# A change to a kernel

A Trainium2 kernel in raw Bass. Each change is traced through the code before it is run; then its result is given, and at the end why.

## The inputs

The reference program's inputs, by name, type and shape:

~~~text
L0_attn_x: float32 [2, 2048, 256]
L0_attn_Wq: float32 [256, 2048]
L0_attn_Wk: float32 [256, 2048]
L0_attn_Wv: float32 [256, 2048]
L0_attn_Wo: float32 [2048, 256]
L0_attn_betas: float32 [1, 16, 1, 128]
L0_ffn_gate_w: float32 [32, 256]
L0_ffn_gate_bias: float32 [32]
L0_ffn_w1: float32 [32, 256, 128]
L0_ffn_w2: float32 [32, 128, 256]
L0_ffn_w3: float32 [32, 256, 128]
L0_ffn_shared_gate: float32 [256, 256]
L0_ffn_shared_up: float32 [256, 256]
L0_ffn_shared_down: float32 [256, 256]
~~~

## The kernel

This version passes the check below. Parts that the changes do not touch are left out, as marked.

~~~python
import concourse.bass as bass
from concourse import mybir
from contextlib import ExitStack
fp32 = mybir.dt.float32
fp32r = mybir.dt.float32r
u32 = mybir.dt.uint32
i32 = mybir.dt.int32
ALU = mybir.AluOpType
ACT = mybir.ActivationFunctionType
AX = mybir.AxisListType
B, S, D = 2, 2048, 256
H, DK = 16, 128
SEG = 64
BLK = 2 * SEG
NBLK = S // BLK
NC = D // 128
HG = 2
NG = H // HG
T = HG * B
ZC = DK + 1
E, F, FS = 32, 128, 256
GR, GE = 4, 8
TOPK = 4
N = B * S
PIECES = H
QR = SEG // PIECES
CAP = 2 * (256 * TOPK // E)
ROW = D + E
QUART = N // 4
ZEROINGS = 64
SENT = -3.4028234663852886e38
BIG = 3.4028234663852886e38
LN_EPS = 1e-5
RSQRT_MAGIC = 1597463007.0
MASKED = -1e30
KSCALE = 1.0 / (DK ** 0.5)
def stand_alone(eng, noted):
    eng.sem_inc(noted, 1)
def link_on(eng, sem, base, noted=None):
    count = [0]
    def link(ins, alone=False):
        count[0] += 1
        ins.then_inc(sem, 1)
        eng.wait_ge(sem, base + count[0])
        if alone:
            stand_alone(eng, noted)
    return link
def attention(nc, ctx, io, scratch):
    def sb(name, shape, dt=fp32):
        return ctx.enter_context(nc.sbuf_tensor(name, shape, dt))
    def sem(name):
        return ctx.enter_context(nc.semaphore(name))
    w_hi = sb("w_hi", [128, NG, 3, NC, HG * DK], fp32r)
    w_lo = sb("w_lo", [128, NG, 3, NC, HG * DK], fp32r)
    w_in = sb("w_in", [128, 3, NC, HG * DK])
    wo = sb("wo", [128, H, D])
# ... lines 57 to 114 left out
    def bank(name):
        return ctx.enter_context(nc.psum_tensor(name, [128, 512], fp32))
# ... lines 117 to 120 left out
    names = ("w_arrived w_hi_done w_lo_done wo_arrived bt_arrived bt_ready ident_ready "
# ... lines 122 to 124 left out
             "q_raw q_exp q_min q_sig k_raw k_exp k_min k_sig k_placed v_ready ksig_ready "
             "s_masked s_max s_shifted s_exp s_sum s_inv p_half p_ready pt_ready cs_ready att_ready "
             "x1_ready x1_normed x1_stored x1t_mm x1t_ready x1t_stored lg_mm lg_exp "
             "row_stored pickt_mm pickv_ready pickv_stored ln1_step ln2_step gate_step "
             "bt_step dve_noted pool_noted").split()
    s = {n: sem(n) for n in names}
# ... lines 131 to 136 left out
    SROWS = [slice(0, SEG), slice(SEG, BLK)]
    OTHER = [slice(SEG, BLK), slice(0, SEG)]
    GATE_STEPS, PICK_STEP, STATS_STEPS, NEWTONS = 20, 15, 5, 3
    LN_STEPS = STATS_STEPS + 3 * NEWTONS
    ZEROED = 16 * (ZEROINGS + 1)
    def blocks(eng, body):
        body(0, True, False)
        with eng.Fori(1, NBLK - 1) as blk:
            body(blk, False, False)
        body(NBLK - 1, False, True)
    block = ctx.enter_context(nc.Block())
    @block.sync
    def _(sp):
# ... lines 150 to 163 left out
        sp.dma_start(gbias[:, :, :], io["gate_bias"].unsqueeze(0).unsqueeze(0)
                     .to_broadcast([128, B, E])).then_inc(s["gb_arrived"], 16)
        def body(blk, first, last):
            if not last:
                sp.wait_ge(s["xt_mm"], blk + 1)
                nxt = x_blocks[bass.ds(blk + 1, 1)] if not first else x_blocks[1:2]
                sp.dma_start(x_in[:, :, :], nxt.rearrange("n p b d -> p (n b) d")
                             ).then_inc(s["x_arrived"], 16)
            if first:
                for g in range(2, NG):
                    load_w(g)
            else:
# ... lines 176 to 178 left out
                sp.wait_ge(s["zero_ready"], 1)
                y_flat = scratch["y_flat"]
                with sp.Fori(0, ZEROINGS) as a:
                    sp.dma_start(y_flat[bass.ds(a, 1), :, :].rearrange("a p n -> p (a n)"),
                                 zero[:, 0:y_flat.shape[2]]).then_inc(s["zeroed"], 16)
                sp.dma_start(scratch["rows"][N:N + CAP, :].rearrange("n d -> (n d)").rearrange(
                    "(p m) -> p m", p=128), zero).then_inc(s["zeroed"], 16)
            else:
                store_rest(blk)
        def load_res(blk):
            if isinstance(blk, int) and blk == 0:
                sp.wait_ge(s["gwt_mm"], 1)
            cur = (x_blocks[blk:blk + 1] if isinstance(blk, int) else x_blocks[bass.ds(blk, 1)])
            cur = cur.rearrange("n p b d -> p (n b) d")
            sp.dma_start(x_res[:, :, :], cur).then_inc(s["xres_arrived"], 16)
        def at(ap, blk):
            return ap[blk - 1:blk] if isinstance(blk, int) else ap[bass.ds(blk - 1, 1)]
        def store_x1(blk):
            sp.wait_ge(s["x1_ready"], blk)
            sp.dma_start(at(scratch["x1"], blk).rearrange("n p d -> p (n d)"),
                         x1[:, :, :].rearrange("p b d -> p (b d)")).then_inc(s["x1_stored"], 16)
        def store_rest(blk):
            sp.wait_ge(s["x1t_ready"], blk)
            sp.dma_start(at(scratch["x1t"], blk).rearrange("n p d -> p (n d)"),
                         x1t[:, :, :, :].rearrange("p c b t -> p (c b t)")
                         ).then_inc(s["x1t_stored"], 16)
            sp.wait_ge(s["gate_step"], GATE_STEPS * blk)
            rows = scratch["rows"][0:N, :].rearrange("(b n p) d -> n p b d", b=B, p=BLK)
            rows = at(rows, blk).rearrange("n p b d -> p (n b) d")
            sp.dma_start(rows, xrow[:, :, :]).then_inc(s["row_stored"], 16)
            sp.wait_ge(s["pickv_ready"], blk)
            picks = scratch["picks"].rearrange("e (b n t) -> n e b t", b=B, t=BLK)
            sp.dma_start(at(picks, blk).rearrange("n e b t -> e (n b) t"), pickv[:, :, :]
                         ).then_inc(s["pickv_stored"], 16)
        blocks(sp, body)
        store_x1(NBLK)
        store_rest(NBLK)
        sp.wait_ge(s["zeroed"], ZEROED)
        sp.wait_ge(s["x1_stored"], 16 * NBLK)
        sp.wait_ge(s["x1t_stored"], 16 * NBLK)
        sp.wait_ge(s["row_stored"], 16 * NBLK)
        sp.wait_ge(s["pickv_stored"], 16 * NBLK)
    @block.gpsimd
    def _(pool):
        nc.gpsimd.memset(ident[:, :], 0.0).then_inc(s["ident_ready"], 1)
        pool.wait_ge(s["ident_ready"], 1)
        nc.gpsimd.affine_select(out=ident[:, :], in_=ident[:, :], compare_op=ALU.not_equal,
                                fill=1.0, base=0, pattern=[[-1, 128]], channel_multiplier=1
                                ).then_inc(s["ident_ready"], 1)
        nc.gpsimd.memset(by_piece[:, :], 0.0).then_inc(s["ident_ready"], 1)
        nc.gpsimd.memset(by_piece_swapped[:, :], 0.0).then_inc(s["ident_ready"], 1)
        pool.wait_ge(s["ident_ready"], 4)
        for m, base, seg_step in ((by_piece, 0, -SEG), (by_piece_swapped, -SEG, SEG)):
            nc.gpsimd.affine_select(out=m[:, :], in_=m[:, :],
                                    compare_op=ALU.not_equal, fill=1.0, base=base,
                                    pattern=[[-1, PIECES], [seg_step, 2], [-PIECES, QR]],
                                    channel_multiplier=1).then_inc(s["ident_ready"], 1)
        pool.wait_ge(s["ident_ready"], 6)
        nc.gpsimd.memset(mask[:, :], 0.0).then_inc(s["const_ready"], 1)
        pool.wait_ge(s["const_ready"], 1)
        for half in range(2):
            rows = slice(SEG * half, SEG * half + SEG)
            nc.gpsimd.affine_select(out=mask[rows, :], in_=mask[rows, :], compare_op=ALU.is_ge,
                                    fill=MASKED, base=0, pattern=[[-1, SEG]],
                                    channel_multiplier=1).then_inc(s["const_ready"], 1)
            pool.wait_ge(s["const_ready"], 2 + half)
        nc.gpsimd.memset(pd[:, :, :], 0.0).then_inc(s["const_ready"], 1)
        nc.gpsimd.iota(desc[:, :, :], pattern=[[-S, B], [-1, BLK]], base=N, channel_multiplier=0,
                       allow_small_or_imprecise_dtypes=True).then_inc(s["desc_ready"], 1)
        pool.wait_ge(s["const_ready"], 4)
        def step(n, first=False):
            pool.wait_ge(s["s_max"], n + 1)
            nc.gpsimd.tensor_tensor(sm[:, :, :], sm[:, :, :],
                                    smx[:, :].unsqueeze(2).to_broadcast([128, T, SEG]),
                                    ALU.subtract).then_inc(s["s_shifted"], 1)
            pool.wait_ge(s["s_inv"], n + 1)
            if not first:
                pool.wait_ge(s["pt_mm"], n)
            for seg in range(2):
                r = SROWS[seg]
                if seg:
                    pool.wait_ge(s["p_half"], n + 1)
                ins = nc.gpsimd.tensor_tensor(pd[r, :, r], sm[r, :, :],
                                              sinv[r, :].unsqueeze(2).to_broadcast([SEG, T, SEG]),
                                              ALU.mult
                                              ).then_inc(s[("p_half", "p_ready")[seg]], 1)
            pool.wait_ge(s["p_ready"], n + 1)
        step(0, True)
        with pool.Fori(1, NBLK * NG) as n:
            step(n)
    @block.scalar
    def _(act):
        act.dma_start(betas, io["betas"].rearrange("a h b d -> (a h b) d")
                      ).then_inc(s["bt_arrived"], 16)
        def split_hi(g):
            act.wait_ge(s["w_arrived"], 48 * (g + 1))
            nc.scalar.activation(w_hi[:, g, :, :, :], w_in[:, :, :, :], ACT.Copy
                                 ).then_inc(s["w_hi_done"], 1)
        def xt_hi_part(count):
            act.wait_ge(s["xt_mm"], count)
            nc.scalar.activation(xt_hi[:, :, :, :].rearrange("p c b t -> p (c b t)"), bank_a[:, :],
                                 ACT.Copy).then_inc(s["xt_hi_ready"], 1)
# ... lines 281 to 288 left out
        def keys(n):
            act.wait_ge(s["k_mm"], n + 1)
            nc.scalar.activation(kraw[:, :, :], bank_k[:, :], ACT.Copy).then_inc(s["k_raw"], 1)
            act.wait_ge(s["q_sig"], n + 1)
            nc.scalar.activation(ex[:, :, :], bank_k[:, :], ACT.Exp).then_inc(s["k_exp"], 1)
        def values(n):
            act.wait_ge(s["v_mm"], n + 1)
            nc.scalar.activation(val_sb[:, :, :, :], bank_v[:, :], ACT.Copy
                                 ).then_inc(s["v_ready"], 1)
        def key_rows(n):
            act.wait_ge(s["kt_mm"], n + 1)
            nc.scalar.activation(ksig[:, :, :], bank_k[:, :], ACT.Copy
                                 ).then_inc(s["ksig_ready"], 1)
# ... lines 302 to 321 left out
        act.wait_ge(s["bt_ready"], 1)
        def body(blk, first, last):
            for g in range(NG):
                n = blk * NG + g
                nxt = not (last and g == NG - 1)
                if not (first and g < 2):
                    act.wait_ge(s["at_mm"], n - 1)
                read_out(n, g, 0)
                act.wait_ge(s["s_shifted"], n + 1)
                nc.scalar.activation(sm[:, :, :], sm[:, :, :], ACT.Exp, scale=KSCALE
                                     ).then_inc(s["s_exp"], 1)
                if nxt:
                    queries(n + 1)
                read_out(n, g, 1)
                act.wait_ge(s["pt_mm"], n + 1)
                nc.scalar.activation(pt[:, :, :], bank_v[:, :], ACT.Copy).then_inc(s["pt_ready"], 1)
                if nxt:
                    keys(n + 1)
                act.wait_ge(s["ct_mm"], n + 1)
                if not (first and g == 0):
                    act.wait_ge(s["att_ready"], 2 * n)
                for j in range(HG):
                    nc.scalar.activation(cs[:, j * B:j * B + B, :],
                                         bank_q[:, j * B * BLK:(j + 1) * B * BLK], ACT.Copy,
                                         scale=omb[:, HG * g + j:HG * g + j + 1]
                                         ).then_inc(s["cs_ready"], 1)
                if first and g + 2 < NG:
                    split_hi(g + 2)
                if nxt:
                    values(n + 1)
                if g == 2 and not first:
                    side_x1t(blk)
                if g == 3 and not first:
                    logits_exp(blk)
                if g == NG - 1 and not first:
                    act.wait_ge(s["x1t_stored"], 16 * blk)
                if g == NG - 2 and not last:
                    act.wait_ge(s["v_mm"], n + 2)
                    xt_hi_part(blk + 2)
                if nxt:
                    key_rows(n + 1)
        def logits_exp(blk):
            act.wait_ge(s["lg_mm"], blk)
            nc.scalar.activation(eg[:, :, :], bank_a[:, 0:B * E], ACT.Exp, scale=-1.0
                                 ).then_inc(s["lg_exp"], 1)
        def side_x1t(blk):
            act.wait_ge(s["x1t_mm"], blk)
            act.wait_ge(s["zeroed"], ZEROED)
            nc.scalar.activation(x1t[:, :, :, :].rearrange("p c b t -> p (c b t)"), bank_a[:, :],
                                 ACT.Copy).then_inc(s["x1t_ready"], 1)
        blocks(act, body)
        side_x1t(NBLK)
        logits_exp(NBLK)
    @block.vector
    def _(dve):
        def split_lo(g):
            dve.wait_ge(s["w_hi_done"], g + 1)
            nc.vector.tensor_tensor(w_lo[:, g, :, :, :].rearrange("p m c n -> p (m c n)"),
                                    w_in[:, :, :, :].rearrange("p m c n -> p (m c n)"),
                                    w_hi[:, g, :, :, :].rearrange("p m c n -> p (m c n)")
                                    .bitcast(fp32), ALU.subtract).then_inc(s["w_lo_done"], 1)
        def norm_stats(w, x_t, done, base):
            st, mv, v, half, guess = w["st"], w["mv"], w["v"], w["a"], w["rs"]
            link = link_on(dve, s[done], base, s["dve_noted"])
            for b in range(B):
                ins = nc.vector.bn_stats(out=st[:, b, :], in_=x_t[:, b, :])
            link(ins, alone=True)
            for b in range(B):
                ins = nc.vector.bn_aggr(out=mv[:, b, :], in_=st[:, b, :])
            link(ins)
            link(nc.vector.tensor_scalar_add(v[:, :], mv[:, :, 1], LN_EPS))
            link(nc.vector.tensor_single_scalar(half[:, :].bitcast(i32), v[:, :].bitcast(i32),
                                                1, ALU.logical_shift_right))
            link(nc.vector.tensor_scalar(guess[:, :].bitcast(i32), half[:, :].bitcast(i32), -1.0,
                                         RSQRT_MAGIC, ALU.mult, ALU.add))
        def norm_newton(w, rounds, done, base):
            v, a, b, rs = w["v"], w["a"], w["b"], w["rs"]
            link = link_on(dve, s[done], base)
            for _ in range(rounds):
                link(nc.vector.tensor_tensor(a[:, :], rs[:, :], rs[:, :], ALU.mult))
                link(nc.vector.scalar_tensor_tensor(out=b[:, :], in0=a[:, :], scalar=-0.5,
                                                    in1=v[:, :], op0=ALU.mult, op1=ALU.mult))
                link(nc.vector.scalar_tensor_tensor(out=rs[:, :], in0=b[:, :], scalar=1.5,
                                                    in1=rs[:, :], op0=ALU.add, op1=ALU.mult))
        def norm_apply(w, out, x_t, done):
            for b in range(B):
                ins = nc.vector.tensor_scalar(out[:, b, 0:D], x_t[:, b, :], w["mv"][:, b, 0:1],
                                              w["rs"][:, b:b + 1], ALU.subtract, ALU.mult)
            ins.then_inc(s[done], 1)
        def x_stats(count):
            dve.wait_ge(s["x_arrived"], 16 * count)
            norm_stats(ln_x, x_in, "ln1_step", (count - 1) * LN_STEPS)
        def x_newton(count, first_round, rounds):
            norm_newton(ln_x, rounds, "ln1_step",
                        (count - 1) * LN_STEPS + STATS_STEPS + 3 * first_round)
        def x_apply():
            norm_apply(ln_x, x_in, x_in, "x_normed")
        def xt_lo_part(count):
            dve.wait_ge(s["xt_hi_ready"], count)
            nc.vector.tensor_tensor(xt_lo[:, :, :, :].rearrange("p c b t -> p (c b t)"),
                                    bank_a[:, :],
                                    xt_hi[:, :, :, :].rearrange("p c b t -> p (c b t)")
                                    .bitcast(fp32), ALU.subtract).then_inc(s["xt_lo_ready"], 1)
        def sigma_q(n, par):
            dve.wait_ge(s["q_exp"], n + 1)
            nc.vector.tensor_scalar_min(ex[:, :, :], ex[:, :, :], 1.0).then_inc(s["q_min"], 1)
            dve.wait_ge(s["q_min"], n + 1)
            nc.vector.scalar_tensor_tensor(
                out=sig[:, par, :, SEG:3 * SEG],
                in0=bank_q[:, :].rearrange("p (t c) -> p t c", t=T), scalar=1.0,
                in1=ex[:, :, :], op0=ALU.add, op1=ALU.max).then_inc(s["q_sig"], 1)
        def sigma_k(n, par):
            dve.wait_ge(s["k_exp"], n + 1)
            nc.vector.tensor_scalar_min(ex[:, :, :], ex[:, :, :], 1.0).then_inc(s["k_min"], 1)
            dve.wait_ge(s["k_min"], n + 1)
            if not (isinstance(n, int) and n == 0):
                dve.wait_ge(s["kt_mm"], n)
            nc.vector.scalar_tensor_tensor(
                out=sigk[:, :, :], in0=bank_k[:, :].rearrange("p (t c) -> p t c", t=T),
                scalar=1.0, in1=ex[:, :, :], op0=ALU.add, op1=ALU.max).then_inc(s["k_sig"], 1)
            dve.wait_ge(s["k_sig"], n + 1)
            for seg in range(2):
                ins = nc.vector.tensor_copy(sig[:, par, :, 3 * SEG * seg:3 * SEG * seg + SEG],
                                            sigk[:, :, SROWS[seg]])
            ins.then_inc(s["k_placed"], 1)
        def delta(n, seg):
            if seg == 0:
                dve.wait_ge(s["v_ready"], n + 1)
            for j in range(HG):
                dve.wait_ge(num_mm[j], 2 * n + seg + 1)
                nc.vector.reciprocal(rden[:, j, seg, :],
                                     chain[j][:, DK:DK + ZC + 1:ZC]).then_inc(den_inv[j], 1)
                dve.wait_ge(den_inv[j], 2 * n + seg + 1)
                r = SROWS[seg]
                for b in range(B):
                    ins = nc.vector.scalar_tensor_tensor(
                        out=dl[seg][r, j * B + b, 0:DK], in0=chain[j][r, b * ZC:b * ZC + DK],
                        scalar=rden[r, j, seg, b:b + 1], in1=val_sb[r, b, j, :],
                        op0=ALU.mult, op1=ALU.subtract)
                ins.then_inc(dl_ready[j], 1)
        def state(n, g, seg):
            for j in range(HG):
                dve.wait_ge(upd_mm[j], 2 * n + seg + 1)
                m = mem[:, HG * g + j, :, :].rearrange("p b z -> p (b z)")
                nc.vector.tensor_tensor(m, m, chain[j][:, 0:B * ZC], ALU.subtract
                                        ).then_inc(mem_ready[j], 1)
        def attend(n, g, blk):
            dve.wait_ge(s["at_mm"], n + 1)
            dve.wait_ge(s["cs_ready"], 2 * n + 2)
            if g == 0 and not (isinstance(n, int) and n == 0):
                dve.wait_ge(s["wo_mm"], blk)
            for j in range(HG):
                h = HG * g + j
                read = bank_a[:, j * B * BLK:(j + 1) * B * BLK].rearrange(
                    "p (a s q) -> p a s q", s=2, q=QR)
                soft = cs[:, j * B:j * B + B, :].rearrange("p b (a s q) -> p (b a) s q", s=2, q=QR)
                for seg in range(2):
                    c = seg * SEG + h * QR
                    ins = nc.vector.scalar_tensor_tensor(
                        out=att[:, :, c:c + QR], in0=read[:, :, seg, :], scalar=beta[:, h:h + 1],
                        in1=soft[:, :, seg, :], op0=ALU.mult, op1=ALU.add)
                ins.then_inc(s["att_ready"], 1)
        def residual(blk):
            dve.wait_ge(s["wo_mm"], blk)
            dve.wait_ge(s["xres_arrived"], 16 * blk)
            nc.vector.tensor_tensor(x1[:, :, :].rearrange("p b d -> p (b d)"), bank_o[:, :],
                                    x_res[:, :, :].rearrange("p b d -> p (b d)"), ALU.add
                                    ).then_inc(s["x1_ready"], 1)
            dve.wait_ge(s["x1_ready"], blk)
            norm_stats(ln_x1, x1, "ln2_step", (blk - 1) * LN_STEPS)
        def x1_newton(blk, first_round, rounds):
            norm_newton(ln_x1, rounds, "ln2_step",
                        (blk - 1) * LN_STEPS + STATS_STEPS + 3 * first_round)
        def x1_apply(blk):
            norm_apply(ln_x1, xrow, x1, "x1_normed")
        def gate_link(blk, before):
            return link_on(dve, s["gate_step"], (blk - 1) * GATE_STEPS + before, s["dve_noted"])
        def gate_scores(blk):
            dve.wait_ge(s["lg_exp"], blk)
            link, v = gate_link(blk, 0), nc.vector
            link(v.tensor_scalar_add(eg[:, :, :], eg[:, :, :], 1.0))
            link(v.reciprocal(score[:, :, :], eg[:, :, :]))
            link(v.tensor_tensor(scb[:, :, :], score[:, :, :], gbias[:, :, :], ALU.add), True)
        def gate_group_sums(blk):
            link, v = gate_link(blk, 3), nc.vector
            for b in range(B):
                for i in range(GR):
                    ins = v.max(g8[:, b, i, :], scb[:, b, GE * i:GE * i + GE])
            link(ins)
            link(v.tensor_tensor(gsx[:, :, 0:GR], g8[:, :, :, 0], g8[:, :, :, 1], ALU.add), True)
        def gate_groups(blk):
            link, v = gate_link(blk, 5), nc.vector
            for b in range(B):
                ins = v.max(gtop[:, b, :], gsx[:, b, :])
            link(ins)
            link(v.tensor_copy(glist[:, :, 0:2], gtop[:, :, 0:2]), True)
            for b in range(B):
                ins = v.match_replace(out=grp[:, b, :], in_to_replace=glist[:, b, :],
                                      in_values=gsx[:, b, :], imm_value=BIG)
            link(ins)
            link(v.tensor_scalar(gm[:, :, :], grp[:, :, 0:GR], BIG, None, ALU.is_equal))
        def gate_best(blk):
            link, v = gate_link(blk, 9), nc.vector
            link(v.tensor_tensor(tmpa[:, :, :].rearrange("p b (g e) -> p b g e", g=GR),
                                 scb[:, :, :].rearrange("p b (g e) -> p b g e", g=GR),
                                 gm[:, :, :].unsqueeze(3).to_broadcast([128, B, GR, GE]), ALU.mult))
            link(v.tensor_scalar_add(tmpx[:, :, 0:E], tmpa[:, :, :], 0.0), True)
            for b in range(B):
                ins = v.max(ttop[:, b, :], tmpx[:, b, 0:E])
            link(ins)
            link(v.tensor_copy(tlist[:, :, 0:TOPK], ttop[:, :, 0:TOPK]), True)
        def gate_picks(blk):
            link, v = gate_link(blk, 13), nc.vector
            for b in range(B):
                ins = v.match_replace(out=trp[:, b, :], in_to_replace=tlist[:, b, :],
                                      in_values=tmpx[:, b, :], imm_value=BIG)
            link(ins)
            link(v.tensor_scalar(pick[:, :, :], trp[:, :, 0:E], BIG, None, ALU.is_equal))
        def gate_weights(blk):
            link, v = gate_link(blk, PICK_STEP), nc.vector
            link(v.tensor_tensor(wsel[:, :, :], score[:, :, :], pick[:, :, :], ALU.mult))
            link(v.tensor_reduce(wsum[:, 0, :], wsel[:, :, :], axis=AX.X, op=ALU.add))
            link(v.tensor_scalar_add(wsum[:, 1, :], wsum[:, 0, :], 1e-20))
            link(v.reciprocal(wsum[:, 2, :], wsum[:, 1, :]))
            for b in range(B):
                ins = v.tensor_scalar(xrow[:, b, D:ROW], wsel[:, b, :], wsum[:, 2, b:b + 1], 2.0,
                                      ALU.mult, ALU.mult)
            link(ins)
        def picks(blk):
            dve.wait_ge(s["pickt_mm"], blk)
            dve.wait_ge(s["desc_ready"], blk)
            pk = bank_a[0:E, 0:B * BLK].rearrange("p (b t) -> p b t", b=B)
            nc.vector.tensor_tensor(pickv[:, :, :], pk, desc[:, :, :], ALU.mult
                                    ).then_inc(s["pickv_ready"], 1)
            dve.wait_ge(s["pickv_ready"], blk)
            nc.vector.tensor_scalar_add(desc[:, :, :], desc[:, :, :], -float(BLK)
                                        ).then_inc(s["desc_ready"], 1)
        nc.vector.memset(mem[:, :, :, 0:DK], 0.0)
        nc.vector.memset(mem[:, :, :, DK:ZC], 1.0 / DK)
        for seg in range(2):
            nc.vector.memset(dl[seg][OTHER[seg], :, :], 0.0)
            nc.vector.memset(dl[seg][SROWS[seg], :, DK:ZC], -1.0)
        nc.vector.memset(gsx[:, :, :], SENT)
        nc.vector.memset(glist[:, :, :], SENT)
        nc.vector.memset(tmpx[:, :, :], SENT)
        nc.vector.memset(tlist[:, :, :], SENT)
        nc.vector.memset(zero, 0.0).then_inc(s["zero_ready"], 1)
        dve.wait_ge(s["zero_ready"], 1)
        x_stats(1)
        x_newton(1, 0, NEWTONS)
        x_apply()
        split_lo(0)
        xt_lo_part(1)
        dve.wait_ge(s["bt_step"], 1)
        link = link_on(dve, s["bt_step"], 1)
        link(nc.vector.tensor_scalar_add(bt[:, 0, :], bt[:, 1, :], 1.0))
        link(nc.vector.reciprocal(beta, bt[:, 0, :]))
        nc.vector.tensor_scalar(omb, beta, -1.0, 1.0, ALU.mult, ALU.add).then_inc(s["bt_ready"], 1)
        split_lo(1)
        sigma_q(0, 0)
        sigma_k(0, 0)
        dve.wait_ge(s["const_ready"], 4)
        dve.wait_ge(s["gb_arrived"], 16)
        def body(blk, first, last):
            for g in range(NG):
                n = blk * NG + g
                nxt = not (last and g == NG - 1)
                dve.wait_ge(s["s_mm"], n + 1)
                for seg in range(2):
                    r = SROWS[seg]
                    ins = nc.vector.tensor_tensor(
                        sm[r, :, :], bank_s[:, :].rearrange("p (t c) -> p t c", t=T)[r, :, r],
                        mask[r, :].unsqueeze(1).to_broadcast([SEG, T, SEG]), ALU.add)
                ins.then_inc(s["s_masked"], 1)
                dve.wait_ge(s["s_masked"], n + 1)
                nc.vector.tensor_reduce(smx[:, :], sm[:, :, :], axis=AX.X, op=ALU.max
                                        ).then_inc(s["s_max"], 1)
                delta(n, 0)
                dve.wait_ge(s["s_exp"], n + 1)
                nc.vector.tensor_reduce(ssum[:, :], sm[:, :, :], axis=AX.X, op=ALU.add
                                        ).then_inc(s["s_sum"], 1)
                dve.wait_ge(s["s_sum"], n + 1)
                nc.vector.reciprocal(sinv[:, :], ssum[:, :]).then_inc(s["s_inv"], 1)
                if not (first and g == 0):
                    attend(n - 1, (g - 1) % NG, blk)
                state(n, g, 0)
                if g == 0 and not last:
                    x_stats(blk + 2)
                if g == 1 and not first:
                    residual(blk)
                if g == 2 and not first:
                    x1_newton(blk, 1, 2)
                if g == 3 and not last:
                    x_newton(blk + 2, 1, 2)
                if g == 4 and not first:
                    gate_scores(blk)
                if g == 5 and not first:
                    gate_groups(blk)
                if g == 6 and not first:
                    gate_picks(blk)
                if g == 7 and not first:
                    picks(blk)
                if nxt:
                    sigma_q(n + 1, (g + 1) % 2)
                delta(n, 1)
                if g == 0 and not last:
                    x_newton(blk + 2, 0, 1)
                if g == 1 and not first:
                    x1_newton(blk, 0, 1)
                if g == 2 and not first:
                    x1_apply(blk)
                if g == 3 and not last:
                    x_apply()
                if g == 4 and not first:
                    gate_group_sums(blk)
                if g == 5 and not first:
                    gate_best(blk)
                if g == 6 and not first:
                    gate_weights(blk)
                if nxt:
                    sigma_k(n + 1, (g + 1) % 2)
                state(n, g, 1)
                if g == NG - 1 and not first:
                    dve.wait_ge(s["x1_stored"], 16 * blk)
                    dve.wait_ge(s["row_stored"], 16 * blk)
                    dve.wait_ge(s["pickv_stored"], 16 * blk)
                if first and g + 2 < NG:
                    split_lo(g + 2)
                if g == NG - 2 and not last:
                    dve.wait_ge(s["v_mm"], n + 2)
                    xt_lo_part(blk + 2)
        blocks(dve, body)
        attend(NBLK * NG - 1, NG - 1, None)
        residual(NBLK)
        x1_newton(NBLK, 0, NEWTONS)
        x1_apply(NBLK)
        gate_scores(NBLK)
        gate_group_sums(NBLK)
        gate_groups(NBLK)
        gate_best(NBLK)
        gate_picks(NBLK)
        gate_weights(NBLK)
        picks(NBLK)
    @block.tensor
    def _(pe):
        mm = nc.tensor.matmul
        def x_transposes():
            for c in range(NC):
                for b in range(B):
                    ins = nc.tensor.transpose(bank_a[:, (c * B + b) * BLK:(c * B + b + 1) * BLK],
                                              x_in[:, b, c * 128:(c + 1) * 128], ident[:, :])
            ins.then_inc(s["xt_mm"], 1)
        def project_t(out_bank, g, m):
            for j in range(HG):
                out = out_bank[:, j * B * BLK:(j + 1) * B * BLK]
                col = slice(j * DK, (j + 1) * DK)
                parts = [(w, x, c) for w, x in ((w_hi, xt_hi), (w_hi, xt_lo), (w_lo, xt_hi))
                         for c in range(NC)]
                for i, (w, x, c) in enumerate(parts):
                    ins = mm(out, w[:, g, m, c, col], x[:, c, :, :].rearrange("p b t -> p (b t)"),
                             start=i == 0, stop=i == len(parts) - 1)
            return ins
        def project_v(g):
            for b in range(B):
                out = bank_v[:, b * HG * DK:(b + 1) * HG * DK]
                parts = [(w, x, c) for w, x in ((w_hi, xt_hi), (w_hi, xt_lo), (w_lo, xt_hi))
                         for c in range(NC)]
                for i, (w, x, c) in enumerate(parts):
                    ins = mm(out, x[:, c, b, :], w[:, g, 2, c, :],
                             start=i == 0, stop=i == len(parts) - 1)
            return ins
        def scores(n, first_ever):
            pe.wait_ge(s["k_raw"], n + 1)
            pe.wait_ge(s["q_raw"], n + 1)
            if not first_ever:
                pe.wait_ge(s["s_masked"], n)
            for t in range(T):
                ins = mm(bank_s[:, t * BLK:(t + 1) * BLK],
                         qraw[:, t, :], kraw[:, t, :], start=True, stop=True)
            ins.then_inc(s["s_mm"], 1)
        def key_transposes(n):
            pe.wait_ge(s["k_sig"], n + 1)
            for t in range(T):
                ins = nc.tensor.transpose(bank_k[:, t * DK:(t + 1) * DK], sigk[:, t, :],
                                          ident[:, :])
            ins.then_inc(s["kt_mm"], 1)
        def numerators(n, g, seg):
            for j in range(HG):
                if not (isinstance(n, int) and n == 0 and seg == 0):
                    pe.wait_ge(mem_ready[j], 2 * n + seg)
                for b in range(B):
                    ins = mm(chain[j][:, b * ZC:(b + 1) * ZC],
                             sig[:, g % 2, j * B + b, seg * BLK:(seg + 1) * BLK],
                             mem[:, HG * g + j, b, :], start=True, stop=True)
                ins.then_inc(num_mm[j], 1)
        def updates(n, seg):
            for j in range(HG):
                pe.wait_ge(dl_ready[j], 2 * n + seg + 1)
                pe.wait_ge(am_ready[j], 2 * n + seg + 1)
                for b in range(B):
                    ins = mm(chain[j][:, b * ZC:(b + 1) * ZC], ksig[:, j * B + b, :],
                             dl[seg][:, j * B + b, :], start=True, stop=True)
                ins.then_inc(upd_mm[j], 1)
        def read_transposes(n, par):
            pe.wait_ge(am_ready[0], 2 * n + 2)
            pe.wait_ge(am_ready[1], 2 * n + 2)
            for t in range(T):
                ins = nc.tensor.transpose(bank_a[:, t * BLK:(t + 1) * BLK], am[:, par, t, :],
                                          by_piece_swapped[:, :])
            ins.then_inc(s["at_mm"], 1)
        def project_out(lo, hi, n=None):
            if lo == 0:
                pe.wait_ge(s["att_ready"], 2 * n)
            for i in range(lo, hi):
                for b in range(B):
                    ins = mm(bank_o[:, b * D:(b + 1) * D], att[:, b * PIECES + i, :], wo[:, i, :],
                             start=(i == 0 and b == 0), stop=(i == PIECES - 1),
                             skip_group_check=True)
            if hi == PIECES:
                ins.then_inc(s["wo_mm"], 1)
        def x1_transposes(blk):
            pe.wait_ge(s["x1_normed"], blk)
            for c in range(NC):
                for b in range(B):
                    ins = nc.tensor.transpose(bank_a[:, (c * B + b) * BLK:(c * B + b + 1) * BLK],
                                              xrow[:, b, c * 128:(c + 1) * 128], ident[:, :])
            ins.then_inc(s["x1t_mm"], 1)
        def logits(blk):
            pe.wait_ge(s["x1t_ready"], blk)
            for b in range(B):
                for c in range(NC):
                    ins = mm(bank_a[:, b * E:(b + 1) * E], x1t[:, c, b, :], gwt[:, c, :],
                             start=c == 0, stop=c == NC - 1)
            ins.then_inc(s["lg_mm"], 1)
        def pick_transposes(blk):
            pe.wait_ge(s["gate_step"], GATE_STEPS * (blk - 1) + PICK_STEP)
            for b in range(B):
                ins = nc.tensor.transpose(bank_a[0:E, b * BLK:(b + 1) * BLK], pick[:, b, :],
                                          ident[:, :])
            ins.then_inc(s["pickt_mm"], 1)
        pe.wait_ge(s["ident_ready"], 6)
        pe.wait_ge(s["x_normed"], 1)
        x_transposes()
        pe.wait_ge(s["gw_arrived"], 16)
        for c in range(NC):
            ins = nc.tensor.transpose(bank_s[:, c * E:(c + 1) * E], gw[:, c * 128:(c + 1) * 128],
                                      ident[0:E, 0:E])
        pe.wait_ge(s["bt_arrived"], 16)
        nc.tensor.transpose(bank_s[:, NC * E:NC * E + H], betas, ident[0:H, 0:H]
                            ).then_inc(s["gwt_mm"], 1)
        pe.wait_ge(s["xt_lo_ready"], 1)
        pe.wait_ge(s["w_lo_done"], 1)
        project_t(bank_q, 0, 0).then_inc(s["q_mm"], 1)
        project_t(bank_k, 0, 1).then_inc(s["k_mm"], 1)
        project_v(0).then_inc(s["v_mm"], 1)
        pe.wait_ge(s["gwt_ready"], 1)
        scores(0, True)
        key_transposes(0)
        pe.wait_ge(s["wo_arrived"], 16)
        def body(blk, first, last):
            for g in range(NG):
                n = blk * NG + g
                gn = (g + 1) % NG
                nxt = not (last and g == NG - 1)
                pe.wait_ge(s["q_sig"], n + 1)
                pe.wait_ge(s["k_placed"], n + 1)
                numerators(n, g, 0)
                if not (first and g == 0):
                    if not first and g == 3:
                        pe.wait_ge(s["x1t_ready"], blk)
                    if not first and g == 4:
                        pe.wait_ge(s["lg_exp"], blk)
                    if not last and g == NG - 1:
                        pe.wait_ge(s["xt_lo_ready"], blk + 2)
                    read_transposes(n - 1, (g - 1) % 2)
                if nxt:
                    if first and g + 1 < NG:
                        pe.wait_ge(s["w_lo_done"], g + 2)
                    if not (first and g == 0):
                        pe.wait_ge(s["cs_ready"], 2 * n)
                    project_t(bank_q, gn, 0).then_inc(s["q_mm"], 1)
                pe.wait_ge(s["ksig_ready"], n + 1)
                updates(n, 0)
                if g == 0 and not first:
                    project_out(0, 6, n)
                elif not first or g:
                    pe.wait_ge(s["att_ready"], 2 * n)
                if g == 7 and not first:
                    pick_transposes(blk)
                if g == NG - 2 and not last:
                    pe.wait_ge(s["x_normed"], blk + 2)
                    x_transposes()
                numerators(n, g, 1)
                if g == 0 and not first:
                    project_out(6, 11)
                if g == NG - 1 and not first:
                    pe.wait_ge(s["pickv_ready"], blk)
                pe.wait_ge(s["p_ready"], n + 1)
                pe.wait_ge(s["v_ready"], n + 1)
                for t in range(T):
                    ins = nc.tensor.transpose(bank_v[:, t * BLK:(t + 1) * BLK], pd[:, t, :],
                                              by_piece[:, :])
                ins.then_inc(s["pt_mm"], 1)
                if nxt:
                    project_t(bank_k, gn, 1).then_inc(s["k_mm"], 1)
                pe.wait_ge(s["pt_ready"], n + 1)
                if nxt:
                    pe.wait_ge(s["q_sig"], n + 2)
                else:
                    pe.wait_ge(s["cs_ready"], 2 * n)
                for t in range(T):
                    ins = mm(bank_q[:, t * BLK:(t + 1) * BLK], val_sb[:, t % B, t // B, :],
                             pt[:, t, :], start=True, stop=True)
                ins.then_inc(s["ct_mm"], 1)
                updates(n, 1)
                if g == 0 and not first:
                    project_out(11, PIECES)
                if g == 2 and not first:
                    x1_transposes(blk)
                if g == 3 and not first:
                    logits(blk)
                if nxt:
                    project_v(gn).then_inc(s["v_mm"], 1)
                    scores(n + 1, False)
                    key_transposes(n + 1)
        blocks(pe, body)
        read_transposes(NBLK * NG - 1, (NG - 1) % 2)
        project_out(0, PIECES, NBLK * NG)
        x1_transposes(NBLK)
        logits(NBLK)
        pick_transposes(NBLK)
def experts(nc, ctx, io, scratch, out):
    def sb(name, shape, dt=fp32):
        return ctx.enter_context(nc.sbuf_tensor(name, shape, dt))
    def sem(name):
        return ctx.enter_context(nc.semaphore(name))
    EB = 4
    NB = E // EB
    TG = 2
    NTG = NBLK // TG
    AHEAD = 2
    FC = FS // 128
    QUARTERS = N // QUART
    YB = 4
    xt = sb("xt_all", [128, NBLK, NC, B, BLK])
    acc = sb("acc", [128, NBLK, B, D])
    w13 = sb("w13", [128, E, NC, 2, F])
    w2 = sb("w2_all", [128, E, D])
    sg = sb("sg", [128, NC, FS])
    su = sb("su", [128, NC, FS])
    sd = sb("sd", [128, FC, D])
    id2 = sb("id2", [64, 64])
    vq = sb("vq", [128, QUART])
    cand = sb("cand", [128, CAP])
    cm = sb("cm", [E, QUARTERS, CAP])
    sel = sb("sel", [E, CAP])
    spare = sb("spare", [E, CAP])
# ... lines 879 to 890 left out
    def bank(name):
        return ctx.enter_context(nc.psum_tensor(name, [128, 512], fp32))
# ... lines 893 to 905 left out
    ROUNDS = CAP // 8
# ... lines 907 to 914 left out
    def span(ap, i, n):
        return ap[i * n:(i + 1) * n] if isinstance(i, int) else ap[bass.ds(i * n, n)]
    block = ctx.enter_context(nc.Block())
    @block.sync
    def _(sp):
        for q in range(QUARTERS):
            sp.dma_start(vq[q * E:(q + 1) * E, :], scratch["picks"][:, q * QUART:(q + 1) * QUART]
                         ).then_inc(s["vq_arrived"], 16)
        for t, n in ((sg, "shared_gate"), (su, "shared_up"), (sd, "shared_down")):
# ... lines 924 to 1008 left out
    def _(act):
        def shared_silu(g):
            for fc in range(FC):
                act.wait_ge(s["g_mm"], FC * g + fc + 1)
                if not (isinstance(g, int) and g == 0):
                    act.wait_ge(s["sh_ready"], FC * (g - 1) + fc + 1)
                nc.scalar.activation(sil[:, fc, :], bank_g[fc][:, :], ACT.Silu
                                     ).then_inc(s["sil_ready"], 1)
        for g in range(AHEAD):
            shared_silu(g)
        def batch(i, par, group):
            act.wait_ge(s["t_mm"], i + 1)
            nc.scalar.activation(rt[:, :, :, :], bank_t[:, :], ACT.Copy).then_inc(s["rt_ready"], 1)
            if group is not None:
                act_shared = lambda: shared_silu(group)
                act_shared()
            act.wait_ge(s["h_mm"], i + 1)
            for half in range(2):
                h = bank_h[half][0:CAP, :].rearrange("p (k w f) -> p k w f", k=2, w=2)
                ins = nc.scalar.activation(hs[:, 2 * half:2 * half + 2, :], h[:, :, 0, :], ACT.Silu)
            ins.then_inc(s["silu_ready"], 1)
        batches(act, batch)
# ... lines 1031 to 1047 left out
        def top8(out, values, r):
            link(nc.vector.max(out[:, 8 * r:8 * r + 8], values))
            link(nc.vector.match_replace(out=values, in_to_replace=out[:, 8 * r:8 * r + 8],
                                         in_values=values, imm_value=-1.0))
# ... lines 1052 to 1109 left out
    def _(pe):
        mm = nc.tensor.matmul
        def shared_up(g, fc):
            x = (xt[:, TG * g:TG * g + TG] if isinstance(g, int) else xt[:, bass.ds(TG * g, TG)])
            if not (isinstance(g, int) and g == 0):
                pe.wait_ge(s["sh_ready"], FC * (g - 1) + fc + 1)
            for w, bank_w, done in ((sg, bank_g, "g_mm"), (su, bank_u, "u_mm")):
                for c in range(NC):
                    ins = mm(bank_w[fc][:, :], w[:, c, fc * 128:(fc + 1) * 128],
                             x[:, :, c, :, :].rearrange("p n b t -> p n (b t)"),
                             start=c == 0, stop=c == NC - 1)
                ins.then_inc(s[done], 1)
        def shared_down(g):
            pe.wait_ge(s["sh_ready"], FC * g + FC)
            for k in range(TG):
                if k or not (isinstance(g, int) and g == 0):
                    pe.wait_ge(s["acc_ready"], TG * g + k)
                for b in range(B):
# ... lines 1128 to 1192 left out
def build(nc, args, out):
    io = dict(zip(("x", "Wq", "Wk", "Wv", "Wo", "betas", "gate_w", "gate_bias", "w1", "w2", "w3",
                   "shared_gate", "shared_up", "shared_down"), args))
    scratch = {
        "x1": nc.dram_tensor("x1_rows", (NBLK, 128, B * D), fp32).ap(),
        "x1t": nc.dram_tensor("x1_normed_t", (NBLK, 128, NC * B * BLK), fp32).ap(),
        "rows": nc.dram_tensor("expert_rows", (N + CAP, ROW), fp32).ap(),
        "picks": nc.dram_tensor("picks", (E, N), fp32).ap(),
        "y": nc.dram_tensor("expert_sums", (N + CAP, D), fp32).ap(),
# ... lines 1202 to 1208 left out
_INS = ['L0_attn_x', 'L0_attn_Wq', 'L0_attn_Wk', 'L0_attn_Wv', 'L0_attn_Wo', 'L0_attn_betas',
        'L0_ffn_gate_w', 'L0_ffn_gate_bias', 'L0_ffn_w1', 'L0_ffn_w2', 'L0_ffn_w3',
        'L0_ffn_shared_gate', 'L0_ffn_shared_up', 'L0_ffn_shared_down']
_OUTS = [((2, 2048, 256), 'float32')]
def kernel(**inputs):
# ... lines 1214 to 1219 left out
    for name in _INS:
        a = _np.ascontiguousarray(inputs[name])
        arrays[f"in_{name}_dram"] = a
        args.append(nc.dram_tensor(f"in_{name}_dram", a.shape, _mybir.dt.from_np(a.dtype),
                                   kind="ExternalInput").ap())
    outs = []
    for i, (shape, dtype) in enumerate(_OUTS):
        dt = _mybir.dt.from_np(_np.dtype(dtype))
        outs.append(nc.dram_tensor(f"out_{i}_dram", shape, dt, kind="ExternalOutput").ap())
# ... lines 1229 to 1233 left out
~~~

## The check

Each version is built for the chip and then run in the instruction-level simulator with its race detector on. The run must end, and the outputs must be finite and agree with the reference within bounds. A version can fail by a data race, a semaphore race, a deadlock, NaN or inf, wrong values, a read of memory that it has not written, or a refusal by the build. The simulator fills memory that was never written with NaN and refuses most reads of bytes that still belong to an earlier tile. The race detector takes semaphore waits and drains, with what follows from them, as order. Queue order serves between TensorE's matmuls and transposes, except in the row-tile case below; on another engine it does not order a compute instruction's write after an earlier compute instruction's read, whatever the distance. It also counts as data races, when nothing orders them, two engines on one PSUM bank and 32-partition quadrant, reads included; two matmuls from different row tiles of one tiling mode into one bank and quadrant; and two Pool instructions in which different Q7 cores both read or both write the same 16 partitions, the cores being counted from each operand's start partition. A wait on an engine's compute instruction covers its earlier compute instructions. Most reads of SBUF or PSUM bytes last written under another tensor's name are refused, padding included.

## Change 1, to the kernel above

~~~diff
--- before.py
+++ after.py
@@ -605,22 +605,6 @@
                 if not (first and g == 0):
                     attend(n - 1, (g - 1) % NG, blk)
                 state(n, g, 0)
-                if g == 0 and not last:
-                    x_stats(blk + 2)
-                if g == 1 and not first:
-                    residual(blk)
-                if g == 2 and not first:
-                    x1_newton(blk, 1, 2)
-                if g == 3 and not last:
-                    x_newton(blk + 2, 1, 2)
-                if g == 4 and not first:
-                    gate_scores(blk)
-                if g == 5 and not first:
-                    gate_groups(blk)
-                if g == 6 and not first:
-                    gate_picks(blk)
-                if g == 7 and not first:
-                    picks(blk)
                 if nxt:
                     sigma_q(n + 1, (g + 1) % 2)
                 delta(n, 1)
@@ -641,6 +625,22 @@
                 if nxt:
                     sigma_k(n + 1, (g + 1) % 2)
                 state(n, g, 1)
+                if g == 0 and not last:
+                    x_stats(blk + 2)
+                if g == 1 and not first:
+                    residual(blk)
+                if g == 2 and not first:
+                    x1_newton(blk, 1, 2)
+                if g == 3 and not last:
+                    x_newton(blk + 2, 1, 2)
+                if g == 4 and not first:
+                    gate_scores(blk)
+                if g == 5 and not first:
+                    gate_groups(blk)
+                if g == 6 and not first:
+                    gate_picks(blk)
+                if g == 7 and not first:
+                    picks(blk)
                 if g == NG - 1 and not first:
                     dve.wait_ge(s["x1_stored"], 16 * blk)
                     dve.wait_ge(s["row_stored"], 16 * blk)
@@ -804,7 +804,7 @@
                 updates(n, 0)
                 if g == 0 and not first:
                     project_out(0, 6, n)
-                elif not first or g:
+                elif g >= NG - 2:
                     pe.wait_ge(s["att_ready"], 2 * n)
                 if g == 7 and not first:
                     pick_transposes(blk)
@@ -836,6 +836,8 @@
                 updates(n, 1)
                 if g == 0 and not first:
                     project_out(11, PIECES)
+                if g < NG - 2 and not (first and g == 0):
+                    pe.wait_ge(s["att_ready"], 2 * n)
                 if g == 2 and not first:
                     x1_transposes(blk)
                 if g == 3 and not first:
~~~

### Trace

1. The hunks, in order.
 - DVE `body`, first hunk: eight side calls leave the place between `state(n, g, 0)` and `sigma_q(n + 1, ...)`. They are `x_stats`, `residual`, `x1_newton(blk, 1, 2)`, `x_newton(blk + 2, 1, 2)`, `gate_scores`, `gate_groups`, `gate_picks` and `picks`. They touch `ln1_step`, `ln2_step`, `gate_step`, `x_arrived`, `bank_a`, `bank_o` and the small norm and gate tiles.
 - DVE `body`, second hunk: the same eight land after `state(n, g, 1)`.
 - PE `body`, third hunk: the early wait on `att_ready >= 2*n` stays only for g >= 6 (plus the one in `project_out` at g == 0).
 - PE `body`, fourth hunk: for g < 6 the same wait comes after `updates(n, 1)`.

2. What stays between the two DVE places is a second group of side calls: after `delta(n, 1)` come `x_newton(blk + 2, 0, 1)` at g 0, `x1_newton(blk, 0, 1)` at g 1, `x1_apply` at g 2, `x_apply` at g 3, `gate_group_sums` at g 4, `gate_best` at g 5 and `gate_weights` at g 6. Each formerly followed its partner of the first group; now each precedes it. At g 0 the order is `x_newton(blk + 2, 0, 1)`, then `x_stats(blk + 2)`.

3. Is that order only a matter of stale values, or do the waits depend on it? `link` does `ins.then_inc(sem, 1)` and then `eng.wait_ge(sem, base + count[0])`, with an absolute base. Constants: LN_STEPS = 5 + 3*3 = 14 and STATS_STEPS = 5.
 - Prologue: `x_stats(1)` has base 0 and five links, so `ln1_step` reaches 5. `x_newton(1, 0, 3)` has base 5 and nine links, so it reaches 14.
 - blk 0, g 0 in the changed code: `x_newton(2, 0, 1)` has base (2-1)*14 + 5 + 0 = 19. Its first link issues `tensor_tensor(a, rs, rs)`, which raises `ln1_step` from 14 to 15, and then DVE waits for 20.

4. Can anything else supply the missing five? The five increments for 15 to 19 belong to `x_stats(2)`, which is now later in the same DVE stream, behind the wait. Every printed use of `"ln1_step"` is in `x_stats` and `x_newton`, both on DVE. An unseen incrementer would also clash with the exact base arithmetic: in the earlier order `x_stats(2)` takes 14 to 19 and the Newton round takes 19 to 22, with no share from elsewhere. The wait for 20 is never met.

5. Is this point reached at all? In blk 0, `first` is true and `last` false, so `if g == 0 and not last` holds.
 - DVE first passes the score mask, `smx`, `delta(0, 0)`, the sums, `state(0, 0, 0)`, `sigma_q(1, 1)` and `delta(0, 1)`.
 - `attend` is skipped by `first and g == 0`; its absence matches the earlier version.
 - `sigma_q(1, 1)` needs `q_exp >= 2`, from `queries(1)`, which is left out in part; its PE feed `project_t(bank_q, 1, 0)` is issued in g 0 and keeps its place and waits.
 - `delta(0, 1)` needs `num_mm[j] >= 2`, from `numerators(0, 0, 1)` on PE.
 - On PE at first, g 0: the old `elif not first or g` was false, the new `elif g >= NG - 2` is false, and the added wait is excluded by `not (first and g == 0)`. PE's g 0 is unchanged.
 None of the moved calls ran between those points at g 0 except `x_stats(2)`, and neither `sigma_q` nor `delta` uses `x_in` or `ln_x`. DVE therefore arrives at the wait.

6. Could a race be met before the stop? The early Newton instruction reads `rs`, whose last write was waited for at `ln1_step >= 14`. It overwrites `a`, whose last reader, the round's second link, was waited for as well. `x_apply` reads only `mv` and `rs`. No unordered access arises; the value in `a` is merely useless.

7. Could the weakened PE wait give a race first? With DVE stopped before `sigma_k(1, 1)`, `k_placed` stays at 1. PE at n = 1 begins with `pe.wait_ge(s["k_placed"], n + 1)`, needing 2, so no PE code from g 1 on runs, and the hunks about `att_ready` are not exercised. Before that, in g 0, PE's `key_transposes(1)` needs `k_sig >= 2`, also from `sigma_k(1, 1)`, so PE stops even earlier, there.

8. The remaining inversions, briefly. At blk 1, g 4, `gate_group_sums(1)` would have base 3 with `gate_step` at 0 and wait for 4 after raising it to 1, another self-wait. At g 1, `x1_newton(1, 0, 1)` would wait for `ln2_step` 6 after raising 0 to 1. Both repeat the same fault but lie behind the first. No operand, tile shape or memory size changes, so nothing there concerns the build.

9. Weighing: the self-wait of DVE on `ln1_step >= 20` with the count at 15 is certain on every schedule and comes in the first block, ahead of every place where the altered PE wait could matter. ScalarE, Pool and SP then starve behind DVE. The forecast is a run that stops making progress: a deadlock.

Verdict before the run: it deadlocks (chance of passing: 2 in 100).

### Result

The version deadlocked.

~~~text
DeadlockException: Deadlock detected!
simulate(): machine quiescent with 22 timeline(s) still parked — deadlock:
  core 0 I-1278: parked on SemWait { wait: SyncWait { sync_type: semaphore, id: 164, ant_name: Some("ln1_step"), wait_mode: sem_ge_imm, wait_value: Some(20), wait_reg: None }, receive_overhead_ns: 7 }
  core 0 I-216: parked on SemWait { wait: SyncWait { sync_type: semaphore, id: 142, ant_name: Some("s_max"), wait_mode: sem_ge_reg, wait_value: None, wait_reg: Some("Pool_tmp_213") }, receive_overhead_ns: 35 }
  core 0 I-282: parked on SemWait { wait: SyncWait { sync_type: semaphore, id: 125, ant_name: Some("kt_mm"), wait_mode: sem_ge_imm, wait_value: Some(2), wait_reg: None }, receive_overhead_ns: 8 }
[cut]
~~~

## Trying a fix

Steps 3 to 5 found it: I-1278, parked on ln1_step at 20, is that first Newton link. Every second-group call must follow its partner behind state(n, g, 1). There picks(blk) also needs updates(n, 1), so PE's earlier pickv_ready wait would close a cycle and must move too.

~~~diff
--- before.py
+++ after.py
@@ -609,18 +609,4 @@
                     sigma_q(n + 1, (g + 1) % 2)
                 delta(n, 1)
-                if g == 0 and not last:
-                    x_newton(blk + 2, 0, 1)
-                if g == 1 and not first:
-                    x1_newton(blk, 0, 1)
-                if g == 2 and not first:
-                    x1_apply(blk)
-                if g == 3 and not last:
-                    x_apply()
-                if g == 4 and not first:
-                    gate_group_sums(blk)
-                if g == 5 and not first:
-                    gate_best(blk)
-                if g == 6 and not first:
-                    gate_weights(blk)
                 if nxt:
                     sigma_k(n + 1, (g + 1) % 2)
@@ -642,4 +628,18 @@
                 if g == 7 and not first:
                     picks(blk)
+                if g == 0 and not last:
+                    x_newton(blk + 2, 0, 1)
+                if g == 1 and not first:
+                    x1_newton(blk, 0, 1)
+                if g == 2 and not first:
+                    x1_apply(blk)
+                if g == 3 and not last:
+                    x_apply()
+                if g == 4 and not first:
+                    gate_group_sums(blk)
+                if g == 5 and not first:
+                    gate_best(blk)
+                if g == 6 and not first:
+                    gate_weights(blk)
                 if g == NG - 1 and not first:
                     dve.wait_ge(s["x1_stored"], 16 * blk)
@@ -815,6 +815,4 @@
                 if g == 0 and not first:
                     project_out(6, 11)
-                if g == NG - 1 and not first:
-                    pe.wait_ge(s["pickv_ready"], blk)
                 pe.wait_ge(s["p_ready"], n + 1)
                 pe.wait_ge(s["v_ready"], n + 1)
@@ -839,4 +837,6 @@
                 if g < NG - 2 and not (first and g == 0):
                     pe.wait_ge(s["att_ready"], 2 * n)
+                if g == NG - 1 and not first:
+                    pe.wait_ge(s["pickv_ready"], blk)
                 if g == 2 and not first:
                     x1_transposes(blk)
~~~

Each pair runs in the order of its bases again, as in the prologue and the tail. The pickv_ready wait now follows updates(n, 1), which state(n, g, 1) needs, yet still precedes the next write of bank_a, read_transposes in the following block. The att_ready wait precedes x1_transposes and logits. The remaining risk is an ordering in left-out ScalarE or SP lines that relied on the old places; a pass is likely. Chance of passing: 87 in 100.

The patched version passed the check.

The pass confirms that the whole patch closes the stall on `ln1_step`; the patched version was not run on a chip. It cures the fault. No run tested the `pickv_ready` hunk alone, so the cycle rests on the code. For the last block, the next `bank_a` write is the tail's `read_transposes`, not one "in the following block". The second group gives up its place before `sigma_k`. Alternatively, by the code and not run, `picks(blk)` could return before `sigma_q`, PE's old wait kept.

## Why change 1 failed

The deciding rule is in the code: `link` increments its semaphore and then waits for an absolute count, so nothing behind that wait in the same stream can supply the increments below its base. Those of `ln1_step` all come from DVE, so here they have to stand earlier in its stream. The original kernel had the same Newton call, protected by `x_stats` standing before `sigma_q`.

A chip would hang too (not run): nothing printed supplies the missing counts, and the debugging page of the Trainium skill lists unsatisfiable semaphore waits as a cause of hangs.

The trace in hindsight. The forecast of a deadlock was right, and step 3 decided it. Step 6 has a false remark: "`x_apply` reads only `mv` and `rs`". `norm_apply(ln_x, x_in, x_in, "x_normed")` also reads `x_in` and writes it; the early Newton round does not touch `x_in`, so the conclusion stands. Step 5 touches `queries`, which is partly left out; the message settles that DVE got past `sigma_q(1, 1)` to the wait. Step 4's doubt about another source of increments is settled as well. Step 8's inversions on `ln2_step` and `gate_step` recount correctly, were not run, and are gone from the patched version, which puts each producer call first. Step 8 missed that the move of `picks(blk)` clashes with PE's `pickv_ready` wait at g 7; that cycle, too, was never reached in a run.

To carry over. When calls that count on one semaphore with absolute bases are moved within a stream, replay their new order against calls left in place: a call whose base assumes increments from a call now later waits on its own stream for ever.
